# A change to a kernel

A Trainium2 kernel in Tile for eight cores. Each change is traced through the code before it is run; then its result is given, and at the end why.

## The reference

~~~python
import numpy as np
import jax
import jax.numpy as jnp
def _softmax(x, axis=-1):
    return jax.nn.softmax(x, axis=axis)
def _gelu(x):
    return jax.nn.gelu(x, approximate=True)
def _silu(x):
    return jax.nn.silu(x)
def _sigmoid(x):
    return jax.nn.sigmoid(x)
def _layernorm(x, axis=-1, eps=1e-05):
    m = jnp.mean(x, axis=axis, keepdims=True)
    v = jnp.var(x, axis=axis, keepdims=True)
    return (x - m) / jnp.sqrt(v + eps)
def _scatter_add(tgt, idx, src, axis=0):
    return tgt.at[idx].add(src)
def _segment_sum(src, seg, n):
    return jax.ops.segment_sum(src, seg, n)
kernel_name = 'mk_cond_resid_d2_seqx_r4_da0455'
def setup_float32(seed: int=0):
    np.random.seed(seed)
    _w = jnp.asarray
    def _rec_inputs():
        import jax
        import jax.numpy as jnp
        _rk = jax.random.key(0)
        x = -0.000125 + 0.9999 * jax.random.normal(jax.random.fold_in(_rk, 1), (2, 1024, 256), jnp.float32)
        _lenS = 1024 - jax.random.randint(jax.random.fold_in(_rk, 7), (2,), 0, max(1, 1024 // 4) + 1, jnp.int32)
        _lenS2 = 1024 - jax.random.randint(jax.random.fold_in(_rk, 8), (2,), 0, max(1, 1024 // 4) + 1, jnp.int32)
        cond_1024 = -0.00493535 + 1.00056 * jax.random.normal(jax.random.fold_in(_rk, 11), (2, 256), jnp.float32)
        return (x, cond_1024)
    x, cond_1024 = _rec_inputs()
    def _L0_cond_setup():
        import jax, jax.numpy as jnp
        import numpy as np
        import math
        N, T, D, H = (64, 128, 256, 256)
        key = jax.random.key(0)
        k1, k2, k3, k4 = jax.random.split(key, 4)
        x = jax.random.normal(k1, (N, T, D), dtype=jnp.float32)
        h0 = jax.random.normal(k2, (N, H), dtype=jnp.float32)
        Wx = jax.random.normal(k3, (D, 4 * H), dtype=jnp.float32) / math.sqrt(D)
        Wh = jax.random.normal(k4, (H, 4 * H), dtype=jnp.float32) / math.sqrt(H)
        b = jnp.zeros((4 * H,), dtype=jnp.float32)
        return {'x': x, 'h0': h0, 'Wx': Wx, 'Wh': Wh, 'b': b}
    _L0_cond_all = _L0_cond_setup()
    _L0_cond_in = {k: v for k, v in _L0_cond_all.items() if k in ('Wx', 'Wh', 'b')}
    del _L0_cond_all
    def _L1_cond_setup():
        import jax, jax.numpy as jnp
        import numpy as np
        D_MODEL = 256
        D_FF = 1024
        N_EXPERTS = 8
        TOP_K = 2
        N_SHARED = 2
        B, T = (4, 512)
        key = jax.random.key(0)
        ks = jax.random.split(key, 9)
        Hs = D_FF // 2
        Hr = D_FF // 4
        inp = {'x': jax.random.normal(ks[0], (B, T, D_MODEL), dtype=jnp.float32), 't_emb': jax.random.normal(ks[1], (B, D_MODEL), dtype=jnp.float32), 'W_router': 0.01 * jax.random.normal(ks[2], (N_EXPERTS, 2 * D_MODEL), dtype=jnp.float32), 'router_bias': jnp.zeros((N_EXPERTS,), dtype=jnp.float32), 's_w1': 0.02 * jax.random.normal(ks[3], (N_SHARED, Hs, D_MODEL), dtype=jnp.float32), 's_w3': 0.02 * jax.random.normal(ks[4], (N_SHARED, Hs, D_MODEL), dtype=jnp.float32), 's_w2': 0.02 * jax.random.normal(ks[5], (N_SHARED, D_MODEL, Hs), dtype=jnp.float32), 'r_w1': 0.02 * jax.random.normal(ks[6], (N_EXPERTS, Hr, D_MODEL), dtype=jnp.float32), 'r_w2': 0.02 * jax.random.normal(ks[7], (N_EXPERTS, D_MODEL, Hr), dtype=jnp.float32)}
        return inp
    _L1_cond_all = _L1_cond_setup()
    _L1_cond_in = {k: v for k, v in _L1_cond_all.items() if k in ('W_router', 'router_bias', 's_w1', 's_w3', 's_w2', 'r_w1', 'r_w2')}
    del _L1_cond_all
    return {'x': x, 'cond_1024': cond_1024, 'L0_cond_Wx': _L0_cond_in['Wx'], 'L0_cond_Wh': _L0_cond_in['Wh'], 'L0_cond_b': _L0_cond_in['b'], 'L1_cond_W_router': _L1_cond_in['W_router'], 'L1_cond_router_bias': _L1_cond_in['router_bias'], 'L1_cond_s_w1': _L1_cond_in['s_w1'], 'L1_cond_s_w3': _L1_cond_in['s_w3'], 'L1_cond_s_w2': _L1_cond_in['s_w2'], 'L1_cond_r_w1': _L1_cond_in['r_w1'], 'L1_cond_r_w2': _L1_cond_in['r_w2']}
def reference_float32(x, cond_1024, L0_cond_Wx, L0_cond_Wh, L0_cond_b, L1_cond_W_router, L1_cond_router_bias, L1_cond_s_w1, L1_cond_s_w3, L1_cond_s_w2, L1_cond_r_w1, L1_cond_r_w2):
    import jax
    import jax.numpy as jnp
    def _L0_cond_ref(x, h0, Wx, Wh, b):
        import jax, jax.numpy as jnp
        import numpy as np
        import math
        N, T, D, H = (64, 128, 256, 256)
        Hdim = h0.shape[1]
        c0 = jnp.zeros_like(h0)
        xW = jnp.einsum('ntd,dk->tnk', x, Wx) + b
        def step(carry, xw_t):
            prev_h, prev_c = carry
            a = xw_t + prev_h @ Wh
            i = jax.nn.sigmoid(a[:, :Hdim])
            f = jax.nn.sigmoid(a[:, Hdim:2 * Hdim])
            o = jax.nn.sigmoid(a[:, 2 * Hdim:3 * Hdim])
            g = jnp.tanh(a[:, 3 * Hdim:])
            next_c = f * prev_c + i * g
            next_h = o * jnp.tanh(next_c)
            return ((next_h, next_c), next_h)
        _, hs = jax.lax.scan(step, (h0, c0), xW)
        return jnp.transpose(hs, (1, 0, 2))
    def _L1_cond_ref(x, t_emb, W_router, router_bias, s_w1, s_w3, s_w2, r_w1, r_w2):
        import jax, jax.numpy as jnp
        import numpy as np
        D_MODEL = 256
        D_FF = 1024
        N_EXPERTS = 8
        TOP_K = 2
        N_SHARED = 2
        B, T = (4, 512)
        Bn, Tn, C = x.shape
        N = Bn * Tn
        x_flat = x.reshape(N, C)
        t_flat = jnp.broadcast_to(t_emb[:, None, :], (Bn, Tn, C)).reshape(N, C)
        shared_out = jnp.zeros_like(x_flat)
        for e in range(N_SHARED):
            h = jax.nn.silu(x_flat @ s_w1[e].T) * (x_flat @ s_w3[e].T)
            shared_out = shared_out + h @ s_w2[e].T
        shared_out = shared_out / N_SHARED
        router_in = jnp.concatenate([x_flat, t_flat], axis=-1)
        s = jax.nn.sigmoid((router_in @ W_router.T).astype(jnp.float32))
        sel_scores = s + router_bias
        _, topk_idx = jax.lax.top_k(sel_scores, TOP_K)
        s_sel = jnp.take_along_axis(s, topk_idx, axis=1)
        denom = jnp.sum(s_sel, axis=1, keepdims=True)
        gates = jnp.where(denom > 1e-09, s_sel / (denom + 1e-09), 1.0 / TOP_K).astype(x.dtype)
        gates_full = jnp.sum(jax.nn.one_hot(topk_idx, N_EXPERTS, dtype=x.dtype) * gates[..., None], axis=1)
        routed_out = jnp.zeros_like(x_flat)
        for e in range(N_EXPERTS):
            h = jax.nn.gelu(x_flat @ r_w1[e].T, approximate=False)
            routed_out = routed_out + h @ r_w2[e].T * gates_full[:, e:e + 1]
        out = (shared_out + routed_out) / (N_SHARED + TOP_K)
        return out.reshape(Bn, Tn, C)
    x = x + _L0_cond_ref(x, cond_1024, L0_cond_Wx, L0_cond_Wh, L0_cond_b)
    x = x + _L1_cond_ref(x, cond_1024, L1_cond_W_router, L1_cond_router_bias, L1_cond_s_w1, L1_cond_s_w3, L1_cond_s_w2, L1_cond_r_w1, L1_cond_r_w2)
    return x
_drawn_inputs = setup_float32
def setup_float32(seed=0):
    import zlib
    import numpy as np
    out = dict(_drawn_inputs(seed))
    spreads = {'L0_cond_b': (0.0, 0.1), 'L1_cond_router_bias': (0.0, 0.737)}
    factors = {'cond_1024': 8.0,
     'L1_cond_W_router': 8.0,
     'L1_cond_s_w1': 8.0,
     'L1_cond_s_w3': 8.0,
     'L1_cond_s_w2': 8.0,
     'L1_cond_r_w1': 5.933,
     'L1_cond_r_w2': 5.759}
    for name, (base, spread) in spreads.items():
        noise = np.random.default_rng([zlib.crc32(name.encode()), seed]).standard_normal(out[name].shape)
        drawn = base * np.exp(spread * noise) if base else spread * noise
        out[name] = jnp.asarray(drawn.astype(out[name].dtype))
    for name, factor in factors.items():
        out[name] = (out[name] * factor).astype(out[name].dtype)
    return out
def setup_inputs():
    return {k: jnp.asarray(v).astype(jnp.bfloat16) for k, v in setup_float32(0).items()}
def reference(**inputs):
    out = reference_float32(**{k: v.astype(jnp.float32) for k, v in inputs.items()})
    return jax.tree.map(lambda v: v.astype(jnp.bfloat16), out)
~~~

## The kernel

This version passes the check below.

~~~python
import concourse.bass as bass
from concourse import mybir
from concourse.masks import make_identity
AF = mybir.ActivationFunctionType
OP = mybir.AluOpType
F32 = mybir.dt.float32
BF = mybir.dt.bfloat16
K = 6
LOW = 4
W = 20
NBS = (74, 74, 64, 64)
STARTS = (0, 74, 148, 212)
NBLK = 4
NT = 276
NEG = -29952.0
ALL = ("core_a", "core_b", "hbm")
GROUP = [list(range(8))]
def input_shard_spec():
    return {
        "L1_cond_r_w1": (ALL, None, None),
        "L1_cond_r_w2": (ALL, None, None),
        "L1_cond_s_w1": ("core_a", ("core_b", "hbm"), None),
        "L1_cond_s_w3": ("core_a", ("core_b", "hbm"), None),
        "L1_cond_s_w2": ("core_a", None, ("core_b", "hbm")),
    }
def kernel(tc, ins, outs):
    nc = tc.nc
    out = outs[0][:, :, :]
    ins = {k: v[tuple(slice(None) for _ in v.shape)] for k, v in ins.items()}
    x = ins["x"].flatten_outer_dims()
    cond = ins["cond_1024"]
    ET = mybir.EngineType
    spid = nc.sync.partition_id()
    own = nc.s_assert_within(spid * 256, 0, 1792, skip_runtime_bounds_check_because="rank is 0 to 7")
    with (
        tc.sbuf_pool(name="sb", bufs=1) as sb,
        tc.psum_pool(name="ps", bufs=1) as pp,
    ):
        def bank(i, dt=F32):
            return pp.tile([128, 512 if dt == F32 else 1024], dt, name=f"bank{i}", tag=f"p{i}")
        xs = sb.tile([128, 2, 256], BF, name="xs")
        xs2 = sb.tile([W, 256], BF, name="xs2")
        wx = sb.tile([128, 2, 1024], BF, name="wx")
        wh = sb.tile([128, 2, 1024], BF, name="wh")
        cT = sb.tile([128, 2], BF, name="cT")
        wxv = ins["L0_cond_Wx"].rearrange("(k p) m -> p k m", p=128)
        whv = ins["L0_cond_Wh"].rearrange("(k p) m -> p k m", p=128)
        dum = sb.tile([1, 1], F32, name="dum")
        nc.gpsimd.memset(dum[:], 0.0)
        c2 = sb.tile([128, 2, 2], BF, name="c2")
        with tc.manual_schedule(engines={ET.Activation}):
            nc.scalar.dma_start(out=wx[:, :, 0:512], in_=wxv[:, :, 0:512])
            with nc.allow_non_contiguous_dma(reason="512 elements"):
                nc.scalar.dma_start(out=c2[:].rearrange("p b k -> p (b k)"), in_=cond.flatten().rearrange("(j p) -> p j", p=128))
            nc.scalar.activation(out=dum[:], in_=dum[:], func=AF.Sigmoid)
        warm = sb.tile([128, 512], BF, name="warm")
        nc.vector.memset(warm[:], 0.0)
        bw = sb.tile([128, 1024], BF, name="bw")
        nc.vector.memset(bw[:], 0.0)
        nc.vector.memset(bw[32:33, 256:512], NEG)
        nc.vector.memset(bw[64:65, 512:768], NEG)
        nc.scalar.dma_start(out=bw[0:1, :], in_=ins["L0_cond_b"][None, :])
        nc.sync.dma_start(out=xs[:], in_=x[bass.ds(own, 256), :].rearrange("(t p) d -> p t d", p=128))
        off = ((spid % 4 + 3) // 4) * W
        row0 = nc.s_assert_within(spid * 256 - off, 0, 1792, skip_runtime_bounds_check_because="rank is 0 to 7")
        nc.sync.dma_start(out=xs2[:], in_=x[bass.ds(row0, W), :])
        nc.sync.dma_start(out=wx[:, :, 512:1024], in_=wxv[:, :, 512:1024])
        nc.sync.dma_start(out=wh[:], in_=whv)
        vpid = nc.vector.partition_id()
        rw1 = sb.tile([128, 2, 256], BF, name="rw1")
        rw2 = sb.tile([128, 2, 256], BF, name="rw2")
        sw1 = sb.tile([128, 256], BF, name="sw1")
        sw3 = sb.tile([128, 256], BF, name="sw3")
        sw2 = sb.tile([128, 2, 128], BF, name="sw2")
        nc.sync.dma_start(out=rw1[:], in_=ins["L1_cond_r_w1"].rearrange("o (k p) d -> p (o k) d", p=128))
        nc.sync.dma_start(out=rw2[:], in_=ins["L1_cond_r_w2"].rearrange("o (k p) d -> p (o k) d", p=128))
        nc.sync.dma_start(out=sw1[:], in_=ins["L1_cond_s_w1"].flatten_outer_dims())
        nc.sync.dma_start(out=sw3[:], in_=ins["L1_cond_s_w3"].flatten_outer_dims())
        nc.sync.dma_start(out=sw2[:], in_=ins["L1_cond_s_w2"].rearrange("o (k p) h -> p (o k) h", p=128))
        wr = sb.tile([8, 512], BF, name="wr")
        nc.sync.dma_start(out=wr[:], in_=ins["L1_cond_W_router"])
        rb = sb.tile([128, 8], BF, name="rb")
        nc.sync.dma_start(out=rb[:], in_=ins["L1_cond_router_bias"].partition_broadcast(128))
        ident = sb.tile([128, 128], BF, name="ident")
        make_identity(nc, ident[:])
        pw0 = bank(7)
        for _ in range(8):
            nc.tensor.matmul(pw0[:], lhsT=warm[:, 0:128], rhs=warm[:], start=True, stop=True)
        first8 = sb.tile([128, 8], F32, name="first8")
        nc.vector.memset(first8[:], 0.0)
        nc.vector.memset(first8[:, 0:1], 1.0)
        nc.vector.memset(first8[:, 4:5], 1.0)
        rr = [sb.tile([128, 96], BF, name=f"rr{i}") for i in range(2)]
        for i in range(2):
            nc.vector.memset(rr[i][:], 0.0)
            nc.vector.memset(rr[i][0:1, :], 1.0)
        nc.vector.tensor_copy(out=rr[0][32:33, W:W + 1], in_=first8[32:33, bass.ds(vpid, 1)])
        nc.vector.tensor_copy(out=rr[0][64:65, W - 1:W], in_=first8[64:65, bass.ds(vpid, 1)])
        h0T = sb.tile([128, 2], BF, name="h0T")
        order = {ET.PE, ET.Activation, ET.DVE}
        xT = sb.tile([128, 2, NT], BF, name="xT")
        with tc.manual_schedule(engines=order):
            for k in range(2):
                pX = bank(6 + k, BF)
                ks = slice(k * 128, (k + 1) * 128)
                for t in range(2):
                    nc.tensor.transpose(pX[:, W + t * 128:W + (t + 1) * 128], xs[:, t, ks], ident[:])
                nc.tensor.transpose(pX[:, 0:W], xs2[:, ks], ident[:W, :W])
                if k == 0:
                    nc.vector.tensor_copy(out=xT[:, k, :], in_=pX[:, 0:NT])
                else:
                    nc.scalar.copy(out=xT[:, k, :], in_=pX[:, 0:NT])
            nc.vector.tensor_copy(out=cT[:].rearrange("p (o k) -> p o k", o=1), in_=c2[:, bass.ds(vpid // 4, 1), :])
            nc.vector.tensor_scalar(out=h0T[:], in0=cT[:], scalar1=first8[:, bass.ds(vpid, 1)], scalar2=None, op0=OP.mult)
        mine = sb.tile([128, 14 * 128], BF, name="mine")
        every = sb.tile([128, 8, 14 * 128], BF, name="every")
        wrT = sb.tile([128, 4, 8], BF, name="wrT")
        blocks = []
        for k in range(2):
            for j in range(2):
                blocks.append(rw1[:, j, k * 128:(k + 1) * 128])
        for k in range(2):
            for j in range(2):
                blocks.append(rw2[:, j, k * 128:(k + 1) * 128])
        for src in (sw1, sw3):
            for k in range(2):
                blocks.append(src[:, k * 128:(k + 1) * 128])
        for j in range(2):
            blocks.append(sw2[:, j, :])
        def prep(g):
            if g == 4:
                pR = bank(6, BF)
                for k in range(4):
                    nc.tensor.transpose(pR[:, k * 8:(k + 1) * 8], wr[:, k * 128:(k + 1) * 128], ident[:8, :8])
                nc.vector.tensor_copy(out=wrT[:].rearrange("p a b -> p (a b)"), in_=pR[:, 0:32])
                with tc.collective(replica_groups=GROUP, shared_outs=[every[:]], sems=1) as cc:
                    (recv,) = cc.sems
                    inc = cc.remote_dma_broadcast_einops(every[:], mine[:], remote_sem=recv, repeat="R p f -> S p R f")
                    cc.wait_inc(recv, inc, acquire=[every[:]])
                return
            pW = bank(7 - g % 2, BF)
            lo, hi = (0, 4, 8, 11)[g], (4, 8, 11, 14)[g]
            for j in range(lo, hi):
                nc.tensor.transpose(pW[:, (j - lo) * 128:(j - lo + 1) * 128], blocks[j], ident[:])
            nc.vector.tensor_copy(out=mine[:, lo * 128:hi * 128], in_=pW[:, 0:(hi - lo) * 128])
        pb_ = [bank(b) for b in range(6)]
        def chunk(b, m):
            if m < 6:
                return pb_[b], m * NBS[b]
            return pb_[4 + b // 2], (b % 2) * 2 * NBS[0] + (m - 6) * NBS[b]
        def opens(b, m):
            return m == 0 or (m == 6 and b in (0, 2))
        hl = [sb.tile([128, 2, NT], BF, name=f"hl{i}") for i in range(2)]
        hb = [sb.tile([128, 2, NT], F32, name=f"hb{i}") for i in range(2)]
        db = [sb.tile([128, 2, NT + 1], BF, name=f"db{i}") for i in range(2)]
        for d in db:
            nc.vector.memset(d[:, :, 0:1], 0.0)
        tl = {}
        for nm, w, lead in (("gi", 2, 0), ("gg", 2, 0), ("fo", 4, 1), ("uu", 2, 1), ("tch", 2, 0)):
            for b in range(NBLK):
                for dt in (BF, F32):
                    tl[nm, b, dt] = sb.tile([128, w, NBS[b] + lead], dt, name=f"{nm}{b}{'l' if dt == BF else 'f'}")
        cb = [sb.tile([128, 2, NBS[b] + 1], F32, name=f"cb{b}") for b in range(NBLK)]
        for dt in (BF, F32):
            for b in range(NBLK):
                nc.gpsimd.memset(tl["fo", b, dt][:, 0:2, 0:1], 0.0)
            nc.gpsimd.memset(tl["uu", 0, dt][:, :, 0:1], 0.0)
        def hist(it):
            return hl[it % 2] if it <= LOW else hb[it % 2]
        def mms(it, b):
            c0, n = STARTS[b], NBS[b]
            chs = (6, 7, 0, 1, 2, 3, 4, 5) if it > 1 or b else (0, 1, 2, 3, 6, 7, 4, 5)
            for m in chs:
                pt, p0 = chunk(b, m)
                o_ap = pt[:, p0:p0 + n]
                ms = slice(m * 128, (m + 1) * 128)
                if it == 1:
                    for k in range(2):
                        nc.tensor.matmul(o_ap, lhsT=wx[:, k, ms], rhs=xT[:, k, c0:c0 + n], start=(k == 0 and opens(b, m)), stop=False, skip_group_check=True)
                    nc.tensor.matmul(o_ap, lhsT=bw[:, ms], rhs=rr[min(b, 1)][:, 0:n], start=False, stop=False, skip_group_check=True)
                else:
                    d = db[(it - 1) % 2]
                    for k in range(2):
                        nc.tensor.matmul(o_ap, lhsT=wh[:, k, ms], rhs=d[:, k, c0:c0 + n], start=False, stop=(it == K and k == 1), skip_group_check=True)
        def initial_hidden():
            for m in (6, 7, 0, 1, 2, 3, 4, 5):
                pt, p0 = chunk(0, m)
                for k in range(2):
                    nc.tensor.matmul(pt[:, p0 + W:p0 + W + 1], lhsT=wh[:, k, m * 128:(m + 1) * 128], rhs=h0T[:, k:k + 1], start=False, stop=False, skip_group_check=True)
        def gates_act(it, b):
            n = NBS[b]
            dt = BF if it <= LOW else F32
            gi, gg, fo = (tl[nm, b, dt] for nm in ("gi", "gg", "fo"))
            pg, p0 = chunk(b, 6)
            nc.scalar.activation(out=gg[:], in_=pg[:, p0:p0 + 2 * n].rearrange("p (a n) -> p a n", a=2), func=AF.Tanh)
            nc.scalar.activation(out=gi[:], in_=pb_[b][:, 0:2 * n].rearrange("p (a n) -> p a n", a=2), func=AF.Sigmoid)
            nc.scalar.activation(out=fo[:, :, 1:], in_=pb_[b][:, 2 * n:6 * n].rearrange("p (a n) -> p a n", a=4), func=AF.Sigmoid)
        def update(it, b):
            n = NBS[b]
            dt = BF if it <= LOW else F32
            gi, gg, fo, uu = (tl[nm, b, dt] for nm in ("gi", "gg", "fo", "uu"))
            nc.vector.tensor_tensor(out=uu[:, :, 1:], in0=gi[:], in1=gg[:], op=OP.mult)
        def carry(it, b):
            uu = tl["uu", b, BF if it <= LOW else F32]
            if b > 0:
                nc.gpsimd.tensor_copy(out=uu[:, :, 0:1], in_=cb[b - 1][:, :, NBS[b - 1]:NBS[b - 1] + 1])
        def scan(it, b):
            dt = BF if it <= LOW else F32
            fo, uu = tl["fo", b, dt], tl["uu", b, dt]
            nc.vector.tensor_tensor_scan(out=cb[b][:].rearrange("p a n -> p (a n)"), data0=fo[:, 0:2, :].rearrange("p a n -> p (a n)"), data1=uu[:].rearrange("p a n -> p (a n)"), initial=0.0, op0=OP.mult, op1=OP.add)
        x2 = sb.tile([128, 2, 256], BF, name="x2")
        def back_act(it, b):
            nc.scalar.activation(out=tl["tch", b, BF if it <= LOW else F32][:], in_=cb[b][:, :, 1:], func=AF.Tanh)
        def hidden(it, b):
            c0, n = STARTS[b], NBS[b]
            dt = BF if it <= LOW else F32
            fo, tch = tl["fo", b, dt], tl["tch", b, dt]
            h = hist(it)[:, :, c0:c0 + n]
            if it == 1:
                dn = db[it % 2][:, :, c0 + 1:c0 + n + 1]
                nc.vector.tensor_tensor(out=dn, in0=fo[:, 2:4, 1:], in1=tch[:], op=OP.mult)
                nc.gpsimd.tensor_copy(out=h, in_=dn)
            else:
                nc.vector.tensor_tensor(out=h, in0=fo[:, 2:4, 1:], in1=tch[:], op=OP.mult)
        def delta(it, b):
            c0, n = STARTS[b], NBS[b]
            h = hist(it)[:, :, c0:c0 + n]
            if it == 1:
                return
            if it < K:
                (nc.gpsimd if it == K - 1 else nc.vector).tensor_tensor(out=db[it % 2][:, :, c0 + 1:c0 + n + 1], in0=h, in1=hist(it - 1)[:, :, c0:c0 + n], op=OP.subtract)
            else:
                lo = max(c0, W)
                src = (xT[:, :, lo:c0 + n], hist(it)[:, :, lo:c0 + n])
                (nc.vector if b else nc.gpsimd).tensor_tensor(out=x2[:, :, lo - W:c0 + n - W], in0=src[0], in1=src[1], op=OP.add)
        slots = [(it, b) for it in range(1, K + 1) for b in range(NBLK)]
        iota = sb.tile([128, 8], F32, name="iota")
        for e in range(8):
            nc.gpsimd.memset(iota[:, e:e + 1], float(e))
        iota_b = iota[:].rearrange("p (o e) -> p o e", o=1).to_broadcast([128, 2, 8])
        s = sb.tile([128, 2, 8], F32, name="s")
        th = sb.tile([128, 2, 8], F32, name="th")
        gates = sb.tile([128, 2, 8], F32, name="gates")
        hall = sb.tile([128, 2, 8, 128], BF, name="hall")
        fin = [sb.tile([128, 256], BF, name=f"fin{t}") for t in range(2)]
        allf = [sb.tile([128, 8, 256], BF, name=f"allf{t}") for t in range(2)]
        nb = [0]
        def rot():
            b_ = (0, 1, 7, 2, 3, 4)[nb[0] % 6]
            nb[0] += 1
            return bank(b_)
        def first_layer(dst, t, srcs):
            for q, pair in enumerate(srcs):
                for k in range(2):
                    nc.tensor.matmul(dst[:, q * 128:(q + 1) * 128], lhsT=pair[k], rhs=x2[:, k, t * 128:(t + 1) * 128], start=(q == 0 and k == 0), stop=(k == 1), skip_group_check=True)
        def shared(t, g):
            pa, pb = rot(), rot()
            first_layer(pa, t, [[every[:, r, (8 + k) * 128:(9 + k) * 128] for k in range(2)] for r in range(4 * g, 4 * g + 4)])
            first_layer(pb, t, [[every[:, r, (10 + k) * 128:(11 + k) * 128] for k in range(2)] for r in range(4 * g, 4 * g + 4)])
            sl = sb.tile([128, 512], BF, name=f"sl{t}{g}")
            nc.scalar.activation(out=sl[:], in_=pa[:], func=AF.Silu)
            nc.vector.scalar_tensor_tensor(out=hall[:, t, 4 * g:4 * g + 4, :].rearrange("p a n -> p (a n)"), in0=pb[:], scalar=0.125, in1=sl[:], op0=OP.mult, op1=OP.mult)
        hhi = sb.tile([128, 2, 256], BF, name="hhi")
        hlo = sb.tile([128, 2, 256], BF, name="hlo")
        def router_known():
            for t in range(2):
                o_ap = pr[:, t * 8:(t + 1) * 8]
                for k in range(2):
                    nc.tensor.matmul(o_ap, lhsT=cT[:, k:k + 1].to_broadcast([128, 128]), rhs=wrT[:, 2 + k, :], start=(t == 0 and k == 0), stop=False, skip_group_check=True)
                for k in range(2):
                    nc.tensor.matmul(o_ap, lhsT=xT[:, k, W + t * 128:W + (t + 1) * 128], rhs=wrT[:, k, :], start=False, stop=False, skip_group_check=True)
        def split(t):
            ts = slice(W + t * 128, W + (t + 1) * 128)
            d = slice(t * 128, (t + 1) * 128)
            nc.gpsimd.tensor_copy(out=hhi[:, :, d], in_=hist(K)[:, :, ts])
            nc.gpsimd.tensor_tensor(out=hlo[:, :, d], in0=hist(K)[:, :, ts], in1=hhi[:, :, d], op=OP.subtract)
        def router(t):
            o_ap = pr[:, t * 8:(t + 1) * 8]
            for i, src in enumerate((hhi, hlo)):
                for k in range(2):
                    nc.tensor.matmul(o_ap, lhsT=src[:, k, t * 128:(t + 1) * 128], rhs=wrT[:, k, :], start=False, stop=(i == 1 and k == 1), skip_group_check=True)
        def gate():
            nc.scalar.activation(out=th[:].rearrange("p a b -> p (a b)"), in_=pr[:, 0:16], func=AF.Tanh, scale=0.5)
            nc.vector.tensor_scalar(out=s[:], in0=th[:], scalar1=0.5, scalar2=0.5, op0=OP.mult, op1=OP.add)
            sel = sb.tile([128, 2, 8], F32, name="sel")
            nc.vector.tensor_tensor(out=sel[:], in0=s[:], in1=rb[:].rearrange("p (o e) -> p o e", o=1).to_broadcast([128, 2, 8]), op=OP.add)
            mx = sb.tile([128, 2, 8], F32, name="mx")
            ix = sb.tile([128, 2, 8], mybir.dt.uint32, name="ix")
            for t in range(2):
                nc.vector.max(out=mx[:, t, :], in_=sel[:, t, :])
            for t in range(2):
                nc.vector.max_index(out=ix[:, t, :], in_max=mx[:, t, :], in_values=sel[:, t, :])
            ixf = sb.tile([128, 2, 2], F32, name="ixf")
            nc.vector.tensor_copy(out=ixf[:], in_=ix[:, :, 0:2])
            m0 = sb.tile([128, 2, 8], F32, name="m0")
            m1 = sb.tile([128, 2, 8], F32, name="m1")
            g = nc.gpsimd
            nc.vector.tensor_tensor(out=m0[:], in0=iota_b, in1=ixf[:, :, 0:1].to_broadcast([128, 2, 8]), op=OP.is_equal)
            nc.vector.tensor_tensor(out=m1[:], in0=iota_b, in1=ixf[:, :, 1:2].to_broadcast([128, 2, 8]), op=OP.is_equal)
            g.tensor_tensor(out=m0[:], in0=m0[:], in1=m1[:], op=OP.add)
            g.tensor_tensor(out=s[:], in0=s[:], in1=m0[:], op=OP.mult)
            d4 = sb.tile([128, 2, 4], F32, name="d4")
            d2 = sb.tile([128, 2, 2], F32, name="d2")
            den = sb.tile([128, 2, 1], F32, name="den")
            g.tensor_tensor(out=d4[:], in0=s[:, :, 0:4], in1=s[:, :, 4:8], op=OP.add)
            g.tensor_tensor(out=d2[:], in0=d4[:, :, 0:2], in1=d4[:, :, 2:4], op=OP.add)
            g.tensor_tensor(out=den[:], in0=d2[:, :, 0:1], in1=d2[:, :, 1:2], op=OP.add)
            r = sb.tile([128, 2, 1], F32, name="r")
            g.tensor_scalar(out=r[:], in0=den[:], scalar1=1e-9, scalar2=None, op0=OP.add)
            ok = sb.tile([128, 2, 1], F32, name="ok")
            g.tensor_scalar(out=ok[:], in0=den[:], scalar1=1e-9, scalar2=0.25, op0=OP.is_gt, op1=OP.mult)
            half = sb.tile([128, 2, 1], F32, name="half")
            g.tensor_scalar(out=half[:], in0=ok[:], scalar1=-0.5, scalar2=0.125, op0=OP.mult, op1=OP.add)
            g.tensor_tensor(out=m0[:], in0=m0[:], in1=half[:].to_broadcast([128, 2, 8]), op=OP.mult)
            return m0, r, ok
        def gate2(m0, r, ok):
            g = nc.gpsimd
            ri = sb.tile([128, 2, 1], F32, name="ri")
            nc.vector.reciprocal(out=ri[:], in_=r[:])
            g.tensor_tensor(out=r[:], in0=ri[:], in1=ok[:], op=OP.mult)
            g.tensor_tensor(out=s[:], in0=s[:], in1=r[:].to_broadcast([128, 2, 8]), op=OP.mult)
            g.tensor_tensor(out=gates[:], in0=s[:], in1=m0[:], op=OP.add)
        ges = {}
        def routed(t, g):
            ph = rot()
            first_layer(ph, t, [[every[:, e, k * 256 + j * 128:k * 256 + (j + 1) * 128] for k in range(2)] for e in (2 * g, 2 * g + 1) for j in range(2)])
            ge = sb.tile([128, 2, 2, 128], BF, name=f"ge{t}{g}")
            nc.scalar.activation(out=ge[:].rearrange("p e j n -> p (e j n)"), in_=ph[:], func=AF.Gelu)
            ges[t, g] = ge
        def base(t):
            o_ap = po[:, t * 256:(t + 1) * 256]
            for k in range(2):
                nc.tensor.matmul(o_ap[:, k * 128:(k + 1) * 128], lhsT=x2[:, k, t * 128:(t + 1) * 128], rhs=ident[:], start=(t == 0 and k == 0), stop=False, skip_group_check=True)
            for r in range(8):
                nc.tensor.matmul(o_ap, lhsT=hall[:, t, r, :], rhs=every[:, r, 12 * 128:14 * 128], start=False, stop=(r == 7), skip_group_check=True)
            nc.scalar.copy(out=base_sb[t][:], in_=o_ap)
        base_sb = [sb.tile([128, 256], F32, name=f"base{t}") for t in range(2)]
        acc = {}
        def second(t, g):
            py2 = rot()
            for i in range(2):
                e = 2 * g + i
                for j in range(2):
                    nc.tensor.matmul(py2[:, i * 256:(i + 1) * 256], lhsT=ges[t, g][:, i, j, :], rhs=every[:, e, 512 + j * 256:512 + (j + 1) * 256], start=(i == 0 and j == 0), stop=(j == 1), skip_group_check=True)
            for i in range(2):
                e = 2 * g + i
                y, ge = py2[:, i * 256:(i + 1) * 256], gates[:, t, e:e + 1]
                a = acc[t, e] = sb.tile([128, 256], F32, name=f"acc{t}{e}")
                if e in (0, 1, 3):
                    nc.scalar.activation(out=a[:], in_=y, func=AF.Copy, scale=ge)
                    if e:
                        nc.gpsimd.tensor_tensor(out=a[:], in0=a[:], in1=acc[t, {1: 0, 3: 1}[e]][:], op=OP.add)
                    continue
                if e == 6:
                    a5 = sb.tile([128, 256], F32, name=f"acc{t}35")
                    nc.vector.tensor_tensor(out=a5[:], in0=acc[t, 3][:], in1=acc[t, 5][:], op=OP.add)
                    prev = a5
                else:
                    prev = {2: base_sb[t], 4: acc.get((t, 2)), 5: acc.get((t, 4)), 7: acc.get((t, 6))}[e]
                nc.vector.scalar_tensor_tensor(out=fin[t][:] if e == 7 else a[:], in0=y, scalar=ge, in1=prev[:], op0=OP.mult, op1=OP.add)
        outv = out.flatten_outer_dims().rearrange("(r t p) d -> t p r d", t=2, p=128)
        def finish(t):
            with tc.collective(replica_groups=GROUP, shared_outs=[allf[t][:]], sems=1) as cc:
                (recv,) = cc.sems
                inc = cc.remote_dma_broadcast_einops(allf[t][:], fin[t][:], remote_sem=recv, repeat="R p f -> S p R f")
                cc.wait_inc(recv, inc, acquire=[allf[t][:]])
            nc.sync.dma_start(out=outv[t], in_=allf[t][:])
        pd = bank(7)
        pr = bank(6)
        with tc.manual_schedule(engines=order):
            for i, (it, b) in enumerate(slots):
                back = slots[i - 2] if i > 1 else None
                if i == 0:
                    mms(1, 0)
                    mms(1, 1)
                    gates_act(1, 1)
                    initial_hidden()
                    gates_act(1, 0)
                    update(1, 1)
                elif i > 1:
                    mms(it, b)
                    gates_act(it, b)
                if i:
                    back_act(*slots[i - 1])
                if back and back[0] > LOW:
                    update(it, b)
                    carry(it, b)
                    hidden(*back)
                    if i == len(slots) - 1:
                        delta(*back)
                        scan(it, b)
                    else:
                        scan(it, b)
                        delta(*back)
                else:
                    if back:
                        hidden(*back)
                    if i != 1:
                        update(it, b)
                    carry(it, b)
                    if back:
                        delta(*back)
                    scan(it, b)
                if 4 <= i < 8:
                    prep(i - 4)
                if i == 9:
                    prep(4)
                if i == 11:
                    router_known()
                if i == len(slots) - 1:
                    split(0)
            for _ in range(5):
                nc.tensor.matmul(pd[:], lhsT=warm[:, 0:128], rhs=warm[:], start=True, stop=True)
            back_act(*slots[-1])
            for sl_ in slots[-2:]:
                hidden(*sl_)
                delta(*sl_)
            split(1)
            po = bank(5)
            shared(0, 0)
            shared(0, 1)
            router(0)
            router(1)
            shared(1, 0)
            gt = gate()
            shared(1, 1)
            gate2(*gt)
            routed(0, 0)
            routed(0, 1)
            base(0)
            routed(0, 2)
            second(0, 0)
            routed(0, 3)
            second(0, 1)
            routed(1, 0)
            second(0, 2)
            routed(1, 1)
            second(0, 3)
            finish(0)
            base(1)
            routed(1, 2)
            second(1, 0)
            routed(1, 3)
            second(1, 1)
            second(1, 2)
            second(1, 3)
            finish(1)
~~~

## The check

Each version is built for the chip and then run in the instruction-level simulator with its race detector on. The run must end, and the outputs must be finite and agree with the reference within bounds. A version can fail by a data race, a semaphore race, a deadlock, NaN or inf, wrong values, a read of memory that it has not written, or a refusal by the build. The simulator fills memory that was never written with NaN and refuses most reads of bytes that still belong to an earlier tile. Tile gives a tile its slot at its first write; tiles of one tag take their slots in the order in which the code first writes them, while other ready work may be reordered; a deadlock over slots is found when the kernel is built. The race detector takes semaphore waits and drains, with what follows from them, as order. Queue order serves between TensorE's matmuls and transposes, except in the row-tile case below; on another engine it does not order a compute instruction's write after an earlier compute instruction's read, whatever the distance. It also counts as data races, when nothing orders them, two engines on one PSUM bank and 32-partition quadrant, reads included; two matmuls from different row tiles of one tiling mode into one bank and quadrant; and two Pool instructions in which different Q7 cores both read or both write the same 16 partitions, the cores being counted from each operand's start partition. A wait on an engine's compute instruction covers its earlier compute instructions. Most reads of SBUF or PSUM bytes last written under another tensor's name are refused, padding included.

## Change 1, to the kernel above

~~~diff
--- before.py
+++ after.py
@@ -1,3 +1,4 @@
+import numpy as np
 import concourse.bass as bass
 from concourse import mybir
 from concourse.masks import make_identity
@@ -13,6 +14,7 @@
 NBLK = 4
 NT = 276
 NEG = -29952.0
+SETTLED = 0.01
 ALL = ("core_a", "core_b", "hbm")
 GROUP = [list(range(8))]
 def input_shard_spec():
@@ -83,6 +85,8 @@
         nc.sync.dma_start(out=rb[:], in_=ins["L1_cond_router_bias"].partition_broadcast(128))
         ident = sb.tile([128, 128], BF, name="ident")
         make_identity(nc, ident[:])
+        ident32 = sb.tile([128, 128], F32, name="ident32")
+        nc.gpsimd.tensor_copy(out=ident32[:], in_=ident[:])
         pw0 = bank(7)
         for _ in range(8):
             nc.tensor.matmul(pw0[:], lhsT=warm[:, 0:128], rhs=warm[:], start=True, stop=True)
@@ -209,6 +213,7 @@
             fo, uu = tl["fo", b, dt], tl["uu", b, dt]
             nc.vector.tensor_tensor_scan(out=cb[b][:].rearrange("p a n -> p (a n)"), data0=fo[:, 0:2, :].rearrange("p a n -> p (a n)"), data1=uu[:].rearrange("p a n -> p (a n)"), initial=0.0, op0=OP.mult, op1=OP.add)
         x2 = sb.tile([128, 2, 256], BF, name="x2")
+        bk = {}
         def back_act(it, b):
             nc.scalar.activation(out=tl["tch", b, BF if it <= LOW else F32][:], in_=cb[b][:, :, 1:], func=AF.Tanh)
         def hidden(it, b):
@@ -242,8 +247,8 @@
         th = sb.tile([128, 2, 8], F32, name="th")
         gates = sb.tile([128, 2, 8], F32, name="gates")
         hall = sb.tile([128, 2, 8, 128], BF, name="hall")
-        fin = [sb.tile([128, 256], BF, name=f"fin{t}") for t in range(2)]
-        allf = [sb.tile([128, 8, 256], BF, name=f"allf{t}") for t in range(2)]
+        fin = [sb.tile([128, 274 - 18 * t], mybir.dt.uint16, name=f"fin{t}") for t in range(2)]
+        allf = [sb.tile([128, 8, 274 - 18 * t], mybir.dt.uint16, name=f"allf{t}") for t in range(2)]
         nb = [0]
         def rot():
             b_ = (0, 1, 7, 2, 3, 4)[nb[0] % 6]
@@ -262,25 +267,25 @@
             nc.vector.scalar_tensor_tensor(out=hall[:, t, 4 * g:4 * g + 4, :].rearrange("p a n -> p (a n)"), in0=pb[:], scalar=0.125, in1=sl[:], op0=OP.mult, op1=OP.mult)
         hhi = sb.tile([128, 2, 256], BF, name="hhi")
         hlo = sb.tile([128, 2, 256], BF, name="hlo")
-        def router_known():
+        def router_known(ct, xcols):
             for t in range(2):
-                o_ap = pr[:, t * 8:(t + 1) * 8]
+                o_ap = bk["r"][:, t * 8:(t + 1) * 8]
                 for k in range(2):
-                    nc.tensor.matmul(o_ap, lhsT=cT[:, k:k + 1].to_broadcast([128, 128]), rhs=wrT[:, 2 + k, :], start=(t == 0 and k == 0), stop=False, skip_group_check=True)
+                    nc.tensor.matmul(o_ap, lhsT=ct[:, k:k + 1].to_broadcast([128, 128]), rhs=wrT[:, 2 + k, :], start=(t == 0 and k == 0), stop=False, skip_group_check=True)
                 for k in range(2):
-                    nc.tensor.matmul(o_ap, lhsT=xT[:, k, W + t * 128:W + (t + 1) * 128], rhs=wrT[:, k, :], start=False, stop=False, skip_group_check=True)
+                    nc.tensor.matmul(o_ap, lhsT=xcols[:, k, t * 128:(t + 1) * 128], rhs=wrT[:, k, :], start=False, stop=False, skip_group_check=True)
         def split(t):
             ts = slice(W + t * 128, W + (t + 1) * 128)
             d = slice(t * 128, (t + 1) * 128)
             nc.gpsimd.tensor_copy(out=hhi[:, :, d], in_=hist(K)[:, :, ts])
             nc.gpsimd.tensor_tensor(out=hlo[:, :, d], in0=hist(K)[:, :, ts], in1=hhi[:, :, d], op=OP.subtract)
         def router(t):
-            o_ap = pr[:, t * 8:(t + 1) * 8]
+            o_ap = bk["r"][:, t * 8:(t + 1) * 8]
             for i, src in enumerate((hhi, hlo)):
                 for k in range(2):
                     nc.tensor.matmul(o_ap, lhsT=src[:, k, t * 128:(t + 1) * 128], rhs=wrT[:, k, :], start=False, stop=(i == 1 and k == 1), skip_group_check=True)
         def gate():
-            nc.scalar.activation(out=th[:].rearrange("p a b -> p (a b)"), in_=pr[:, 0:16], func=AF.Tanh, scale=0.5)
+            nc.scalar.activation(out=th[:].rearrange("p a b -> p (a b)"), in_=bk["r"][:, 0:16], func=AF.Tanh, scale=0.5)
             nc.vector.tensor_scalar(out=s[:], in0=th[:], scalar1=0.5, scalar2=0.5, op0=OP.mult, op1=OP.add)
             sel = sb.tile([128, 2, 8], F32, name="sel")
             nc.vector.tensor_tensor(out=sel[:], in0=s[:], in1=rb[:].rearrange("p (o e) -> p o e", o=1).to_broadcast([128, 2, 8]), op=OP.add)
@@ -328,7 +333,7 @@
             nc.scalar.activation(out=ge[:].rearrange("p e j n -> p (e j n)"), in_=ph[:], func=AF.Gelu)
             ges[t, g] = ge
         def base(t):
-            o_ap = po[:, t * 256:(t + 1) * 256]
+            o_ap = bk["o"][:, t * 256:(t + 1) * 256]
             for k in range(2):
                 nc.tensor.matmul(o_ap[:, k * 128:(k + 1) * 128], lhsT=x2[:, k, t * 128:(t + 1) * 128], rhs=ident[:], start=(t == 0 and k == 0), stop=False, skip_group_check=True)
             for r in range(8):
@@ -357,16 +362,134 @@
                     prev = a5
                 else:
                     prev = {2: base_sb[t], 4: acc.get((t, 2)), 5: acc.get((t, 4)), 7: acc.get((t, 6))}[e]
-                nc.vector.scalar_tensor_tensor(out=fin[t][:] if e == 7 else a[:], in0=y, scalar=ge, in1=prev[:], op0=OP.mult, op1=OP.add)
+                nc.vector.scalar_tensor_tensor(out=fin[t][:, 0:256].bitcast(BF) if e == 7 else a[:], in0=y, scalar=ge, in1=prev[:], op0=OP.mult, op1=OP.add)
         outv = out.flatten_outer_dims().rearrange("(r t p) d -> t p r d", t=2, p=128)
         def finish(t):
             with tc.collective(replica_groups=GROUP, shared_outs=[allf[t][:]], sems=1) as cc:
                 (recv,) = cc.sems
                 inc = cc.remote_dma_broadcast_einops(allf[t][:], fin[t][:], remote_sem=recv, repeat="R p f -> S p R f")
                 cc.wait_inc(recv, inc, acquire=[allf[t][:]])
-            nc.sync.dma_start(out=outv[t], in_=allf[t][:])
+            nc.sync.dma_start(out=outv[t], in_=allf[t][:, :, 0:256].bitcast(BF))
+        def moe(mid, end0, end1):
+            shared(0, 0)
+            shared(0, 1)
+            router(0)
+            router(1)
+            shared(1, 0)
+            gt = gate()
+            shared(1, 1)
+            gate2(*gt)
+            mid()
+            routed(0, 0)
+            routed(0, 1)
+            base(0)
+            routed(0, 2)
+            second(0, 0)
+            routed(0, 3)
+            second(0, 1)
+            routed(1, 0)
+            second(0, 2)
+            routed(1, 1)
+            second(0, 3)
+            end0()
+            base(1)
+            routed(1, 2)
+            second(1, 0)
+            routed(1, 3)
+            second(1, 1)
+            second(1, 2)
+            second(1, 3)
+            end1()
+        halo = sb.tile([128, 2, 257], F32, name="halo")
+        carried = fin[0][:, 256:274].bitcast(F32)
+        def change():
+            g = nc.gpsimd
+            g.tensor_tensor(out=halo[:], in0=hist(K)[:, :, W - 1:NT], in1=hist(K - 1)[:, :, W - 1:NT], op=OP.subtract)
+            g.tensor_copy(out=carried[:, 1:3], in_=hist(K)[:, :, W - 1])
+            g.tensor_copy(out=carried[:, 3:5], in_=cb[0][:, :, W])
+            g.tensor_copy(out=carried[:, 5:7], in_=hist(K)[:, :, NT - 1])
+            g.tensor_copy(out=carried[:, 7:9], in_=cb[3][:, :, NBS[3]])
+            nc.vector.tensor_reduce(out=carried[:, 0:1], in_=halo[:], axis=mybir.AxisListType.XY, op=OP.max, apply_absolute_value=True)
+        def unsettled():
+            got = allf[0][:, :, 256:274].bitcast(F32)
+            four = got.rearrange("p (b r) c -> p b r c", b=2)
+            gaps = sb.tile([128, 32], F32, name="gaps")
+            nc.vector.tensor_tensor(out=gaps[:, 0:24].rearrange("p (b r c) -> p b r c", b=2, r=3), in0=four[:, :, 1:4, 1:5], in1=four[:, :, 0:3, 5:9], op=OP.subtract)
+            nc.vector.tensor_copy(out=gaps[:, 24:32], in_=got[:, :, 0])
+            worst = sb.tile([128, 1], F32, name="worst")
+            nc.vector.tensor_reduce(out=worst[:], in_=gaps[:], axis=mybir.AxisListType.X, op=OP.max, apply_absolute_value=True)
+            pt = bank(6)
+            nc.tensor.transpose(pt[0:1, 0:128], worst[:], ident32[:])
+            top = sb.tile([1, 1], F32, name="top")
+            nc.vector.tensor_reduce(out=top[:], in_=pt[0:1, 0:128], axis=mybir.AxisListType.X, op=OP.max)
+            return top
+        def sequential():
+            wh32 = sb.tile([128, 2, 1024], F32, name="wh32")
+            nc.vector.tensor_copy(out=wh32[:], in_=wh[:])
+            xa = sb.tile([128, 2, 2048], BF, name="xa")
+            hs = sb.tile([128, 2, 2048], F32, name="hs")
+            for j in range(16):
+                xf = sb.tile([128, 256], BF, name=f"xf{j % 2}")
+                nc.sync.dma_start(out=xf[:], in_=x[j * 128:(j + 1) * 128, :])
+                pX = bank(6, BF)
+                for k in range(2):
+                    nc.tensor.transpose(pX[:, k * 128:(k + 1) * 128], xf[:, k * 128:(k + 1) * 128], ident[:])
+                nc.vector.tensor_copy(out=xa[:, :, j * 128:(j + 1) * 128], in_=pX[:, 0:256].rearrange("p (k n) -> p k n", k=2))
+            h = sb.tile([128, 2, 2], F32, name="h_now")
+            c = sb.tile([128, 2, 2], F32, name="c_now")
+            nc.vector.tensor_copy(out=h[:].rearrange("p k b -> p b k"), in_=c2[:])
+            nc.vector.memset(c[:], 0.0)
+            xb = sb.tile([128, 2, 2, 8], BF, name="xb")
+            h8 = sb.tile([128, 2, 2, 8], F32, name="h8")
+            sg = sb.tile([128, 6, 2], F32, name="sg")
+            tg = sb.tile([128, 2, 2], F32, name="tg")
+            ug = sb.tile([128, 2, 2], F32, name="ug")
+            xav = xa[:].rearrange("p k (b t) -> p k b t", b=2)
+            hsv = hs[:].rearrange("p k (b t) -> p k b t", b=2)
+            with tc.For_i(0, 128, 1) as iv:
+                for b in range(2):
+                    nc.vector.tensor_copy(out=xb[:, :, b, :], in_=xav[:, :, b, bass.ds(iv * 8, 8)])
+                pa = bank(0)
+                for m in range(8):
+                    ms = slice(m * 128, (m + 1) * 128)
+                    o_ap = pa[:, m * 16:(m + 1) * 16]
+                    for k in range(2):
+                        nc.tensor.matmul(o_ap, lhsT=wx[:, k, ms], rhs=xb[:, k].rearrange("p b t -> p (b t)"), start=(m == 0 and k == 0), stop=False, skip_group_check=True)
+                    nc.tensor.matmul(o_ap, lhsT=bw[0:1, ms], rhs=rr[1][0:1, 0:16], start=False, stop=False, skip_group_check=True)
+                pav = pa[:, 0:128].rearrange("p (m b t) -> p m b t", m=8, b=2)
+                for t in range(8):
+                    for m in range(8):
+                        for k in range(2):
+                            nc.tensor.matmul(pav[:, m, :, t], lhsT=wh32[:, k, m * 128:(m + 1) * 128], rhs=h[:, k, :], start=False, stop=(k == 1), skip_group_check=True)
+                    nc.scalar.activation(out=sg[:], in_=pav[:, 0:6, :, t], func=AF.Sigmoid)
+                    nc.scalar.activation(out=tg[:], in_=pav[:, 6:8, :, t], func=AF.Tanh)
+                    nc.vector.tensor_tensor(out=ug[:], in0=sg[:, 0:2, :], in1=tg[:], op=OP.mult)
+                    nc.vector.tensor_tensor(out=c[:], in0=c[:], in1=sg[:, 2:4, :], op=OP.mult)
+                    nc.vector.tensor_tensor(out=c[:], in0=c[:], in1=ug[:], op=OP.add)
+                    nc.scalar.activation(out=tg[:], in_=c[:], func=AF.Tanh)
+                    nc.vector.tensor_tensor(out=h[:], in0=sg[:, 4:6, :], in1=tg[:], op=OP.mult)
+                    nc.vector.tensor_copy(out=h8[:, :, :, t], in_=h[:])
+                for b in range(2):
+                    nc.vector.tensor_copy(out=hsv[:, :, b, bass.ds(iv * 8, 8)], in_=h8[:, :, b, :])
+            rows = out.flatten_outer_dims()
+            ct = sb.tile([128, 2], BF, name="ct")
+            xc = sb.tile([128, 2, 256], BF, name="xc")
+            hc = sb.tile([128, 2, 256], F32, name="hc")
+            with tc.For_i(0, 8, 1) as jv:
+                nc.vector.tensor_copy(out=xc[:], in_=xa[:, :, bass.ds(jv * 256, 256)])
+                nc.vector.tensor_copy(out=hc[:], in_=hs[:, :, bass.ds(jv * 256, 256)])
+                nc.vector.tensor_copy(out=ct[:].rearrange("p (o k) -> p o k", o=1), in_=c2[:, bass.ds(jv // 4, 1), :])
+                nc.vector.tensor_tensor(out=x2[:], in0=xc[:], in1=hc[:], op=OP.add)
+                nc.vector.tensor_copy(out=hhi[:], in_=hc[:])
+                nc.vector.tensor_tensor(out=hlo[:], in0=hc[:], in1=hhi[:], op=OP.subtract)
+                bk["r"] = bank(6)
+                bk["o"] = bank(5)
+                router_known(ct, xc)
+                def store(t):
+                    nc.sync.dma_start(out=rows[bass.ds(jv * 256 + t * 128, 128), :], in_=fin[t][:, 0:256].bitcast(BF))
+                moe(lambda: None, lambda: store(0), lambda: store(1))
         pd = bank(7)
-        pr = bank(6)
+        bk["r"] = bank(6)
         with tc.manual_schedule(engines=order):
             for i, (it, b) in enumerate(slots):
                 back = slots[i - 2] if i > 1 else None
@@ -406,7 +529,7 @@
                 if i == 9:
                     prep(4)
                 if i == 11:
-                    router_known()
+                    router_known(cT, xT[:, :, W:NT])
                 if i == len(slots) - 1:
                     split(0)
             for _ in range(5):
@@ -416,32 +539,9 @@
                 hidden(*sl_)
                 delta(*sl_)
             split(1)
-            po = bank(5)
-            shared(0, 0)
-            shared(0, 1)
-            router(0)
-            router(1)
-            shared(1, 0)
-            gt = gate()
-            shared(1, 1)
-            gate2(*gt)
-            routed(0, 0)
-            routed(0, 1)
-            base(0)
-            routed(0, 2)
-            second(0, 0)
-            routed(0, 3)
-            second(0, 1)
-            routed(1, 0)
-            second(0, 2)
-            routed(1, 1)
-            second(0, 3)
-            finish(0)
-            base(1)
-            routed(1, 2)
-            second(1, 0)
-            routed(1, 3)
-            second(1, 1)
-            second(1, 2)
-            second(1, 3)
-            finish(1)
+            bk["o"] = bank(5)
+            moe(change, lambda: finish(0), lambda: finish(1))
+            top = unsettled()
+        bad = nc.values_load(top[:].bitcast(mybir.dt.int32), min_val=0, max_val=2**31 - 1, skip_runtime_bounds_check_because="any bit pattern of a maximum of absolute values")
+        with tc.If(bad > int(np.float32(SETTLED).view(np.int32))):
+            sequential()
~~~

### Trace

1. The diff, hunk by hunk.
- `import numpy as np` and `SETTLED = 0.01`: host-side constants.
- `ident32`: a [128,128] F32 tile, copied from `ident` on Pool.
- `bk = {}` replaces the names `pr` and `po` with `bk["r"]` (tag p6) and `bk["o"]` (tag p5).
- `fin[t]` and `allf[t]` become uint16, 274 columns wide for t=0 and 256 for t=1.
- `router_known(ct, xcols)` takes its operands as arguments.
- `second` and `finish` view columns 0:256 as BF.
- `moe(mid, end0, end1)` holds the old tail, with callbacks.
- `halo`, `carried`, `change`, `unsettled`: a convergence measure, partly carried inside collective 0, then one transpose in tag p6.
- `sequential`: a fallback with two `For_i` loops, banks 6, 0, 5 and the `rot` banks.
- `values_load` and `tc.If` guard the fallback.

2. Widened message. `fin[0]` is 274 uint16, 548 bytes a row. `carried = fin[0][:, 256:274].bitcast(F32)` starts at byte 512 and holds 9 floats, so it is 4-byte aligned. In `allf[0]` the row step is also 548 bytes, 137 floats, so the F32 view of each of the 8 rows stays aligned. Is every sent byte written? Columns 0:256 come from the e == 7 `scalar_tensor_tensor`. Floats 1:3, 3:5, 5:7 and 7:9 come from four Pool copies, and float 0 from the `tensor_reduce`. That is 9 of 9. `fin[1]` has 256 columns, all written by e == 7.

3. Does the output DMA now cast? The Trainium skill's DMA page allows a cast only on the GpSimd path. `in_=allf[t][:, :, 0:256].bitcast(BF)` gives BF to a BF output on `nc.sync`, so no cast occurs. The collective moves uint16 to uint16.

4. Sources of `change`. `hist(K)` is `hb[0]` and `hist(K - 1)` is `hb[1]`, since 5 and 6 exceed LOW. Both are F32 and filled by `hidden` over STARTS 0, 74, 148, 212, through 276. Columns 19:276 are 257, matching `halo`'s [128,2,257]. `cb[0]` is [128,2,75] with a leading carry column, so state 19 sits at index 20 = W. `cb[3]` is 65 wide, and index 64 is its last state. All were written by the last scans, and `change` is placed after the final `hidden`.

5. Can `change` jam an ordered queue? PE, ACT and DVE keep code order. Pool's subtraction depends on `hidden` of slots 22 and 23, already earlier on DVE. The DVE reduction of `halo` follows `gate2`'s reciprocal and waits for Pool. Pool's `gate2` work needs that earlier reciprocal, and nothing in `change` on Pool needs a later DVE instruction. The chain runs backwards in program order only, so no cycle forms. Pool's operands are all SBUF and all start at partition 0, so each Q7 core keeps its own 16 partitions.

6. `unsettled`. `gaps[:, 0:24]` viewed as b=2, r=3 gives c=4. In0 is `four[:, :, 1:4, 1:5]` and in1 `four[:, :, 0:3, 5:9]`, both [128,2,3,4]. Rank r's state before its own rows is set against rank r-1's last state, h with h and c with c. Columns 24:32 take `got[:, :, 0]`, eight values. All 32 columns are written before the reduction. The reads follow `cc.wait_inc(recv, inc, acquire=[allf[t][:]])` of `finish(0)`.

7. The transpose. `worst` is [128,1] F32, `ident32` F32 and `pt` F32, so the dtypes agree. The output is [1,128] on one partition. Tag p6 was last held by `bk["r"]`, whose last reader is the tanh in `gate`, far earlier. DVE then reduces the 128 written columns only.

8. The branch. `top` is a maximum of absolute values, so its sign bit is 0 and integer order equals float order. A NaN pattern exceeds the threshold and takes the fallback. Every core reads the same gathered numbers, and `sequential` contains no collective, so a split decision would not hang a peer either.

9. Fallback loading. For j=0, 1, ..., 15, `xf` alternates tags xf0 and xf1, and each trip takes a new bank 6 tile. Transposes write columns 0:256 and the copy reads 0:256. `xa` is filled over 2048 tokens at j=15. `h` takes `c2` with b and k exchanged, which matches `c2`'s [p, b, k] layout. `c` is zeroed, as `c0` is in the reference.

10. First loop, trips 0, 64 and 127: offsets iv*8 are 0, 512 and 1016, so the last trip ends at 1024. `pa` columns are m*16 + b*8 + t, 128 in all, inside one bank. Do the accumulate bits hold? Only m=0, k=0 has start=True. By the Trainium skill's PSUM rules that clears the bank's bits, so m=1..7 overwrite first and add afterwards. Bias comes from `bw[0:1, ms]` against `rr[1][0:1, 0:16]`, which is 1. For each t, 16 F32 matmuls add Wh·h into columns `pav[:, m, :, t]`. Both operands are F32.

11. Is the one-row bias matmul a row-tile conflict with the full-height matmuls? It starts at partition 0, and no second row tile of that mode writes the bank. The others use all 128 rows, another mode. The stated conflict needs two row tiles of one mode.

12. Gate order: `sg` holds i, f, o at m 0:6 and `tg` holds g at 6:8. `c*f`, then `+ i*g`, then `o*tanh(c)` match the reference. ACT reads `pa` while PE waits on the next `h`, and Tile orders engines within a bank.

13. Second loop, jv=0, 3 and 7: columns 0, 768 and 1792, batch jv//4 = 0, 0, 1. `hhi`, `hlo`, `x2`, `xc` and `ct` are filled before `router_known` and `moe`. Main-path `rot` calls number 8+8+8 = 24, so `nb % 6` is 0 on entry; each trip's 24 calls repeat the same banks. Repeated names such as `sel` or `acc00` reuse one-slot tags, and each wait points to an earlier tile's readers.

14. Outside manual order, could a start=False matmul overtake the opening one in `bk["o"]`? `base(0)`'s opener needs only `x2` and `ident`, both ready earlier, and same-bank TensorE writes keep queue order. This closes on readiness.

15. Space. New large tiles are `xa` 8192, `hs` 16384, `wh32` 8192, `halo` 2056 and `hc` 2048 bytes. With about 145 KiB already present the sum is near 180 KiB, well below roughly 208 KiB.

16. Output. If the fallback runs, its row stores follow `finish`'s stores to the same tensor, which Tile tracks. If it does not run, the numbers are the former ones, since `change` only reads states and writes separate columns.

17. Weighing. No certain fault appears. The riskiest new access is the F32 view in `allf[0]`, closed by the 548-byte row and the acquire in `finish`. Residual doubt lies in builder acceptance of `values_load`, `apply_absolute_value` and the loops inside `tc.If`, whose rules are not printed. The forecast is a pass.

Verdict before the run: it passes the check (chance of passing: 73 in 100).

### Result

The version passed the check.

## Why change 1 passed

A near version produced NaN or inf:

~~~text
concourse.bass_interp.WorkerFailure: Worker process crashed during simulation: 2 (exit code 1), 4 (exit code 1), 5 (exit code 1)
Worker 2 raised bass_rust.NonfiniteError: fin0_273 has 6 nan elements, 0.017107664233576642%
(The other workers' errors are in this exception's `raised`, and on stderr.)
~~~

From that version to this one:

~~~diff
--- before.py
+++ after.py
@@ -248,6 +248,6 @@
         gates = sb.tile([128, 2, 8], F32, name="gates")
         hall = sb.tile([128, 2, 8, 128], BF, name="hall")
-        fin = [sb.tile([128, 274 - 18 * t], BF, name=f"fin{t}") for t in range(2)]
-        allf = [sb.tile([128, 8, 274 - 18 * t], BF, name=f"allf{t}") for t in range(2)]
+        fin = [sb.tile([128, 274 - 18 * t], mybir.dt.uint16, name=f"fin{t}") for t in range(2)]
+        allf = [sb.tile([128, 8, 274 - 18 * t], mybir.dt.uint16, name=f"allf{t}") for t in range(2)]
         nb = [0]
         def rot():
@@ -363,5 +363,5 @@
                 else:
                     prev = {2: base_sb[t], 4: acc.get((t, 2)), 5: acc.get((t, 4)), 7: acc.get((t, 6))}[e]
-                nc.vector.scalar_tensor_tensor(out=fin[t][:, 0:256] if e == 7 else a[:], in0=y, scalar=ge, in1=prev[:], op0=OP.mult, op1=OP.add)
+                nc.vector.scalar_tensor_tensor(out=fin[t][:, 0:256].bitcast(BF) if e == 7 else a[:], in0=y, scalar=ge, in1=prev[:], op0=OP.mult, op1=OP.add)
         outv = out.flatten_outer_dims().rearrange("(r t p) d -> t p r d", t=2, p=128)
         def finish(t):
@@ -370,5 +370,5 @@
                 inc = cc.remote_dma_broadcast_einops(allf[t][:], fin[t][:], remote_sem=recv, repeat="R p f -> S p R f")
                 cc.wait_inc(recv, inc, acquire=[allf[t][:]])
-            nc.sync.dma_start(out=outv[t], in_=allf[t][:, :, 0:256])
+            nc.sync.dma_start(out=outv[t], in_=allf[t][:, :, 0:256].bitcast(BF))
         def moe(mid, end0, end1):
             shared(0, 0)
@@ -487,5 +487,5 @@
                 router_known(ct, xc)
                 def store(t):
-                    nc.sync.dma_start(out=rows[bass.ds(jv * 256 + t * 128, 128), :], in_=fin[t][:, 0:256])
+                    nc.sync.dma_start(out=rows[bass.ds(jv * 256 + t * 128, 128), :], in_=fin[t][:, 0:256].bitcast(BF))
                 moe(lambda: None, lambda: store(0), lambda: store(1))
         pd = bank(7)
~~~

The place most easily broken is the float payload inside the broadcast. `carried = fin[0][:, 256:274].bitcast(F32)` writes nine floats over eighteen 16-bit columns. Read as bfloat16, the low half of an ordinary float is an arbitrary pattern, and some patterns have an all-ones exponent and a nonzero mantissa: a NaN, although the float is finite.

The near version declared `fin` and `allf` as `BF`. Its run stopped with "fin0_273 has 6 nan elements, 0.017107664233576642%". That share is 6 of 128 × 274 = 35072, the whole tile, so for this read, of the tile without a bitcast, the check counts elements in the tile's own dtype. The 1152 low halves would give about 4 or 5 such patterns by chance, which fits 6. The instruction is not named; likely it is the broadcast reading `fin[t][:]`.

In the passing version `mybir.dt.uint16` makes every pattern an integer. The numeric columns become BF again through `fin[t][:, 0:256].bitcast(BF)` at the writer and in the fallback's `store`, and through `allf[t][:, :, 0:256].bitcast(BF)` at the output DMA, which also leaves that DMA without a cast. The deciding rule comes from the message and the stated check: NaN on the way fails.

The receiving side holds because `unsettled` reads `allf[0]`, which `acquire=[allf[t][:]]` makes wait for the count.

On a chip. No chip run of this version is shown, and a pass in the simulator leaves that open.

The trace in hindsight. The forecast was right. Steps 2 and 3 came nearest: every sent byte is written, and both sides of the collective are uint16. Neither asked what the float halves mean under the tile's dtype, which is the risk the near version met; step 17 credits the row size and the acquire instead.

Step 15, "about 145 KiB already present": the declared shapes add up to roughly 129 KiB per partition before padding. Its conclusion stands.

The result settles that the build accepts `values_load`, `apply_absolute_value` and loops inside `tc.If`. No print shows that the arm was entered, so steps 9 to 14 on the fallback's values and order remain not run as far as shown; step 14 rested on readiness, a guess about scheduling.

To carry over. When raw bits of one dtype ride in a tile of another, check that the carrier's dtype has no NaN patterns, since a finiteness check may read the whole tile in its own dtype.
